# A change to a kernel

A Trainium2 kernel in raw Bass. Each change is traced through the code before it is run; then its result is given, and at the end why.

## The inputs

From the reference program:

~~~python
kernel_name = 'mk_cond_seq_d1_seqx_r4_f95b9b'
~~~

The reference program's inputs, by name, type and shape:

~~~text
x: float32 [64, 64, 256]
cond_1024: float32 [64, 256]
L0_cond_W_mod: float32 [256, 1536]
L0_cond_b_mod: float32 [1536]
L0_cond_W_qkv: float32 [256, 3072]
L0_cond_W_out: float32 [1024, 256]
L0_cond_b_out: float32 [256]
L0_cond_W1: float32 [256, 1024]
L0_cond_b1: float32 [1024]
L0_cond_W2: float32 [1024, 256]
L0_cond_b2: float32 [256]
~~~

## The kernel

This version passes the check below. Parts that the changes do not touch are left out, as marked.

~~~python
import concourse.bass as bass
from concourse import mybir
from contextlib import ExitStack
F32 = mybir.dt.float32
F32R = mybir.dt.float32r
ALU = mybir.AluOpType
ACT = mybir.ActivationFunctionType
AX = mybir.AxisListType
P = 128
BATCH, SEQ, DIM = 64, 64, 256
HEADS, DH = 16, 64
INNER = HEADS * DH
MLP = 1024
EPS = 1e-5
TILES = 2
TOK = TILES * P
NB = TOK // SEQ
STEPS = BATCH * SEQ // TOK
DC = DIM // P
PAIRS = HEADS // 2
MC = MLP // P
# ... lines 22 to 36 stand in the diff
def apart(engine, passed, count):
    if not isinstance(count, int):
        engine.sem_inc(passed, 1)
def dit_block_kernel(nc, x, cond, w_mod, b_mod, w_qkv, w_out, b_out, w1, b1, w2, b2, out):
    ctx = ExitStack()
    with ctx:
        def sb(name, shape, dt=F32):
            return ctx.enter_context(nc.sbuf_tensor(name, shape, dt))
        def sem(name):
            return ctx.enter_context(nc.semaphore(name))
# ... lines 47 to 49 left out
        wout_hi, wout_lo = (sb(f"wout_{k}", [P, PAIRS, DIM], F32R) for k in ("hi", "lo"))
        w1_hi, w1_lo = (sb(f"w1_{k}", [P, DC, MLP], F32R) for k in ("hi", "lo"))
        w2_hi, w2_lo = (sb(f"w2_{k}", [P, MC, DIM], F32R) for k in ("hi", "lo"))
# ... lines 53 to 60 stand in the diff
        h2_hi, h2_lo = (sb(f"h2_{k}", [P, DC, TOK], F32R) for k in ("hi", "lo"))
        h1 = sb("h1", [P, DC, TOK])
        h2 = sb("h2", [P, DC, TOK])
# ... lines 64 to 69 stand in the diff
        mod_t = sb("mod_t", [P, 4, DC, BATCH])
        ident = sb("ident", [P, P])
        ones = sb("ones", [1, BATCH])
# ... lines 73 to 75 left out
        stats2 = sb("stats2", [P, TILES, 6])
        mv1 = sb("mv1", [P, TILES, 2])
        mv2 = sb("mv2", [P, TILES, 2])
        rstd1 = sb("rstd1", [P, TILES])
        rstd2 = sb("rstd2", [P, TILES])
        var1 = sb("var1", [P, TILES])
        var2 = sb("var2", [P, TILES])
        row_max = sb("row_max", [P, TILES, 2, 2 * HP])
        row_sum = sb("row_sum", [P, TILES, 2, 2 * HP])
        row_inv = sb("row_inv", [P, TILES, 2, 2 * HP])
        wmod = qk[:, :, :].rearrange("p a b -> p (a b)")[:, 0:DC * 6 * DIM].rearrange("p (c n) -> p c n", c=DC)
        c_in, c_exp = x2[0:BATCH, 0, :], x2[0:BATCH, 1, :]
# ... lines 88 to 97 stand in the diff
        pt_ps = ctx.enter_context(nc.psum_tensor("probs_t_ps", [P, HALF], F32))
        av_ps = [ctx.enter_context(nc.psum_tensor(f"att{i}", [P, HALF], F32)) for i in range(2)]
        cond_in, wmod_in, consts_in = sem("cond_in"), sem("wmod_in"), sem("consts_in")
        stage_in, w_hi_made, w_lo_made = sems("stage_in", 3), sem("w_hi_made"), sem("w_lo_made")
        filled, ident_made, ones_made = sem("filled"), sem("ident_made"), sem("ones_made")
        c_exp_made, silu_step, silu_t_ps = sem("c_exp_made"), sem("silu_step"), sem("silu_t_ps")
        silu_t_made, mod_ps, mod_made, gates_made = sem("silu_t_made"), sem("mod_ps"), sem("mod_made"), sem("gates_made")
        x_in, xres_in, gate1_in, gate2_in, stored = (sem(n) for n in ("x_in", "xres_in", "gate1_in", "gate2_in", "stored"))
        s_done, v_done, pt_done, av_done = sems("s_done", 4), sems("v_done", 4), sems("pt_done", 4), sems("av_done", 4)
        ln1t_done, ln2t_done = sem("ln1t_done"), sem("ln2t_done")
        qk_done, ff1_done, ff2_done, o_done = sems("qk_done", 8), sems("ff1_done", 4), sems("ff2_done", 2), sems("o_done", 2)
        pe_passed, dve_passed = sem("pe_passed"), sem("dve_passed")
        exp_made, v_made, pt_made, att_hi_made = sems("exp_made", 4), sems("v_made", 4), sems("pt_made", 4), sems("att_hi_made", 4)
        qk_made, gelu_made = sems("qk_made", 8), sems("gelu_made", 4)
        h1_hi_made, h2_hi_made = sem("h1_hi_made"), sem("h2_hi_made")
        max_made, sub_made, sum_made, inv_made = sems("max_made", 2), sems("sub_made", 4), sems("sum_made", 2), sems("inv_made", 2)
        scaled1, scaled2, h1_lo_made, h2_lo_made = sem("scaled1"), sem("scaled2"), sem("h1_lo_made"), sem("h2_lo_made")
        stats1_made, stats2_made = sems("stats1_made", 2), sems("stats2_made", 2)
        mv1_made, mv2_made, xn1_made, xn2_made = sem("mv1_made"), sems("mv2_made", 2), sems("xn1_made", 2), sems("xn2_made", 2)
        g_hi_made, g_lo_made, att_lo_made = sems("g_hi_made", 4), sems("g_lo_made", 4), sems("att_lo_made", 4)
        o_biased, y_biased = sems("o_biased", 2), sems("y_biased", 2)
        var1_made, rstd1_made, var2_made, rstd2_made = sem("var1_made"), sem("rstd1_made"), sems("var2_made", 2), sems("rstd2_made", 2)
        norm_made, h1_made, h2_made = sems("norm_made", 4), sem("h1_made"), sem("h2_made")
        o_gated, x2_made, y_gated, y_made = sems("o_gated", 2), sems("x2_made", 2), sems("y_gated", 2), sems("y_made", 2)
# ... lines 122 to 126 left out
        def _(sp):
# ... lines 128 to 153 left out
            for i, src in enumerate(sources):
# ... lines 155 to 160 left out
                if i == 1:
# ... lines 162 to 166 left out
                    sp.dma_start(gate_rows, gates).then_inc(stored, 16)
                if i == 2:
                    load_x(1, Turn(2, 1))
            sp.wait_ge(stored, 16)
# ... lines 171 to 183 left out
            sp.wait_ge(stored, 16 * (STEPS + 1))
        @block.tensor
        def _(pe):
            drained = {}
            def three_products(ps, terms, done=None):
                n = len(terms)
                for i, (a_hi, a_lo, b_hi, b_lo) in enumerate(terms):
                    pe_mm(ps, a_hi, b_hi, i == 0, False)
                    pe_mm(ps, a_hi, b_lo, False, False)
                    last = pe_mm(ps, a_lo, b_hi, False, i == n - 1)
                if done is not None:
# ... lines 195 to 219 stand in the diff
                    pe.wait_ge(h1_lo_made, this.made)
                tok, cols = slice(t * P, (t + 1) * P), slice(2 * INNER + n * HALF, 2 * INNER + (n + 1) * HALF)
                three_products(dense[bank][:, :, :].rearrange("p a b -> p (a b)"),
# ... lines 223 to 229 stand in the diff
                for t in range(TILES):
                    for c in range(DC):
                        last = nc.tensor.transpose(dense[bank][:, c, t * P:(t + 1) * P], xn[:, t, c * P:(c + 1) * P], ident[:, :])
# ... lines 233 to 239 stand in the diff
                    pe.wait_ge(h2_lo_made, prev.made)
                for j in range(2):
                    cols = slice((2 * u + j) * P, (2 * u + j + 1) * P)
                    three_products(dense[bank][:, j, :],
                                   [(w1_hi[:, c, cols], w1_lo[:, c, cols], h2_hi[:, c, :], h2_lo[:, c, :])
# ... lines 245 to 251 stand in the diff
                    pe.wait_ge(h1_lo_made, nxt.made)
                for j in range(2):
                    cols = slice((2 * u + j) * P, (2 * u + j + 1) * P)
# ... lines 255 to 257 left out
                drained[bank] = (qk_made[u], nxt.made)
            def transpose_probs(t, half, this):
                n = 2 * t + half
                hold(pe, pt_made[(n - 1) % 4], this.before if n == 0 else this.made)
                pe.wait_ge(norm_made[n], this.made)
# ... lines 263 to 299 stand in the diff
                        pe.wait_ge(g_hi_made[u], prev.made)
                        pe.wait_ge(g_lo_made[u], prev.made)
                tok = slice(t * P, (t + 1) * P)
                three_products(dense[bank][:, 0, :],
                               [(g_hi[:, m, tok], g_lo[:, m, tok], w2_hi[:, m, :], w2_lo[:, m, :])
                                for m in range(MC)], ff2_done[t])
                drained[bank] = (y_biased[t], prev.made)
# ... lines 307 to 352 stand in the diff
            for c in range(DC):
                last = nc.tensor.transpose(s_ps[0][:, c * BATCH:(c + 1) * BATCH], silu[:, c * P:(c + 1) * P], ident[0:BATCH, 0:BATCH])
# ... lines 355 to 357 left out
            for k, section in enumerate((0, 1, 3, 4)):
                for c in range(DC):
                    cols = slice(section * DIM + c * P, section * DIM + (c + 1) * P)
# ... lines 361 to 365 left out
            for g, section in enumerate((2, 5)):
                cols = slice(section * DIM, (section + 1) * DIM)
                ps = av_ps[1][0:BATCH, g * DIM:(g + 1) * DIM]
                for kc in range(DC):
                    pe_mm(ps, silu_t[:, kc, :], wmod[:, kc, cols], kc == 0, False)
                last = pe_mm(ps, ones[:, :], bmod_row[:, cols], False, True)
# ... lines 372 to 378 stand in the diff
                project_qk(u, first)
            step(0, has_prev=False)
            with pe.Fori(1, STEPS - 1) as s:
# ... lines 382 to 388 stand in the diff
            ff2(1, last)
        @block.scalar
        def _(act):
            def copy_bank(dst, src, made):
                nc.scalar.activation(dst, src, ACT.Copy).then_inc(made, 1)
            def high_part(dst, src, whole_made, made, turn):
                act.wait_ge(whole_made, turn.made)
# ... lines 396 to 414 stand in the diff
                if u >= 2:
# ... lines 416 to 467 stand in the diff
            nc.scalar.activation(c_exp, c_in, ACT.Exp, scale=-1.0).then_inc(c_exp_made, 1)
            act.wait_ge(silu_t_ps, 1)
# ... lines 470 to 472 left out
            first = Turn(1, 0)
            targets = [wqkv_hi[:, :, 0:INNER], wqkv_hi[:, :, INNER:2 * INNER], wqkv_hi[:, :, 2 * INNER:], wout_hi, w1_hi, w2_hi]
            def split_weights(i):
                act.wait_ge(stage_in[i % 3], 16 * (i // 3 + 1))
                dst = targets[i][:, :, :]
                nc.scalar.activation(dst, stage[i % 3].rearrange("p (c n) -> p c n", c=dst.shape[1]), ACT.Copy).then_inc(w_hi_made, 1)
# ... lines 479 to 495 left out
        def _(dve):
            def heads(ap):
                return ap.rearrange("p (g k) -> p g k", k=SEQ)
            def by_row(ap):
                return ap.unsqueeze(2).to_broadcast([P, 2 * HP, SEQ])
# ... lines 501 to 523 stand in the diff
                apart(dve, dve_passed, turn.made)
                last = nc.vector.bn_aggr(mv[:, t, :], stats[:, t, :])
                if mv_done is not None:
                    last.then_inc(mv_done, 1)
            def normalise(src, t, mv, rstd, dst, made):
                nc.vector.tensor_scalar(dst[:, t, :], src[:, t, :], mv[:, t, 0:1], rstd[:, t:t + 1],
                                        ALU.subtract, ALU.mult).then_inc(made[t], 1)
# ... lines 531 to 533 left out
                    row_stats(x_ln, t, stats1, mv1, stats1_made, mv1_made if t == 1 else None, turn)
            def ln1_rows(turn):
# ... lines 536 to 546 stand in the diff
                dve.wait_ge(hi_made, turn.made)
                nc.vector.tensor_tensor(lo[:, :, :], src[:, :, :], hi[:, :, :].bitcast(F32), ALU.subtract).then_inc(made, 1)
            def split_gelu(u, prev):
                dve.wait_ge(gelu_made[u], prev.made)
                g = gelu[:, u % 2, :].rearrange("p (a b) -> p a b", a=2)
                hi, lo = g_hi[:, 2 * u:2 * u + 2, :], g_lo[:, 2 * u:2 * u + 2, :]
# ... lines 553 to 614 stand in the diff
            dve.wait_ge(silu_step, 1)
            nc.vector.reciprocal(c_exp, c_exp).then_inc(silu_step, 1)
            dve.wait_ge(silu_step, 2)
            nc.vector.tensor_tensor(silu, c_in, c_exp, ALU.mult).then_inc(silu_step, 1)
            first, second = Turn(1, 0), Turn(2, 1)
# ... lines 620 to 622 left out
            for k in range(4):
                ps = av_ps[0][:, k * DC * BATCH:(k + 1) * DC * BATCH].rearrange("p (c b) -> p c b", c=DC)
                if k in (SC1, SC2):
                    nc.vector.tensor_scalar(mod_t[:, k, :, :], ps, 1.0, None, ALU.add).then_inc(mod_made, 1)
# ... lines 627 to 633 left out
            def split_weights(i):
                dve.wait_ge(w_hi_made, i + 1)
# ... lines 636 to 642 stand in the diff
            for i in range(2, 6):
                split_weights(i)
            dve.wait_ge(consts_in, 48)
            step(0, has_prev=False)
            with dve.Fori(1, STEPS - 1) as s:
# ... lines 648 to 660 stand in the diff
                nc.gpsimd.tensor_tensor(var, mv, eps[:, 0:width], ALU.add).then_inc(var_done, 1)
                pool.wait_ge(var_done, count)
                nc.gpsimd.tensor_tensor(rstd, var, minus_half[:, 0:width], ALU.pow).then_inc(rstd_done, 1)
            def ln1_root(turn):
                pool.wait_ge(mv1_made, turn.made)
                reciprocal_root(mv1[:, :, 1], var1[:, :], rstd1[:, :], var1_made, rstd1_made, turn.made, TILES)
# ... lines 667 to 679 stand in the diff
                hv = h[:, :, :].rearrange("p c (b k) -> p c b k", b=NB)
                nc.gpsimd.tensor_tensor(hv, hv, mod_t[:, section, :, at_b].unsqueeze(3).to_broadcast([P, DC, NB, SEQ]),
                                        ALU.add).then_inc(made, 1)
            def gated_sum(t, buf, biased, gate, gated, addend, dst, made, turn):
                pool.wait_ge(biased[t], turn.made)
# ... lines 685 to 710 stand in the diff
            pool.wait_ge(filled, 3)
            nc.gpsimd.affine_select(out=ident[:, :], in_=ident[:, :], compare_op=ALU.not_equal, fill=1.0,
                                    base=0, pattern=[[-1, P]], channel_multiplier=1).then_inc(ident_made, 1)
            first = Turn(1, 0)
# ... lines 715 to 720 stand in the diff
            step(STEPS - 1, has_next=False)
            last = Turn(STEPS, STEPS - 1)
# ... lines 723 to 729 stand in the diff
    import numpy as _np
    import concourse.bacc as _bacc
# ... lines 732 to 743 left out
~~~

## The check

Each version is built for the chip and then run in the instruction-level simulator with its race detector on. The run must end, and the outputs must be finite and agree with the reference within bounds. A version can fail by a data race, a semaphore race, a deadlock, NaN or inf, wrong values, a read of memory that it has not written, or a refusal by the build. The simulator fills memory that was never written with NaN and refuses most reads of bytes that still belong to an earlier tile.

## Change 1, to the kernel above

~~~diff
--- before.py
+++ after.py
@@ -22,15 +22,21 @@
 HALF = 512
 HP = HALF // P
 SH1, SC1, SH2, SC2 = range(4)
+UNITS = ["v0", "v1", "v2", "ln2t", "v3", "ln1t", "ff1_0", "ff1_1", "ff1_2", "ff1_3", "qk0", "qk1", "qk2", "qk3",
+         "ff2_0", "qk4", "o0", "qk5", "ff2_1", "qk6", "qk7", "o1"]
+BANK = {unit: i % 3 for i, unit in enumerate(UNITS)}
 class Turn:
     def __init__(self, made, before):
         self.made, self.before = made, before
+        self.halves = None
 def turns(engine, s):
     if isinstance(s, int):
         counts = [s - 1, s, s + 1, s + 2]
     else:
         counts = [engine.snap(s - 1), s, engine.snap(s + 1), engine.snap(s + 2)]
     return [Turn(counts[i + 1], counts[i]) for i in range(3)]
+def count_halves(engine, s, this):
+    this.halves = [2 * s + 1, 2 * s + 2] if isinstance(s, int) else [engine.snap(s * 2 + 1), engine.snap(s * 2 + 2)]
 def hold(engine, sem, count):
     if not isinstance(count, int) or count > 0:
         engine.wait_ge(sem, count)
@@ -53,8 +59,8 @@
         qk = sb("qk", [P, 2 * PAIRS, TOK])
         v = sb("v", [P, TILES, INNER])
         probs = sb("probs", [P, TILES, 2, HALF])
-        pt_gelu = sb("pt_gelu", [P, 4, HALF])
-        probs_t, gelu = pt_gelu[:, 0:2, :], pt_gelu[:, 2:4, :]
+        probs_t = sb("probs_t", [P, 2, HP, 2, 2, SEQ])
+        gelu = sb("gelu", [P, 2, HALF])
         att_hi, att_lo = (sb(f"att_{k}", [P, TILES, PAIRS, P], F32R) for k in ("hi", "lo"))
         g_hi, g_lo = (sb(f"g_{k}", [P, MC, TOK], F32R) for k in ("hi", "lo"))
         h1_hi, h1_lo = (sb(f"h1_{k}", [P, DC, TOK], F32R) for k in ("hi", "lo"))
@@ -64,6 +70,7 @@
         x_ln, xn1, x_res, xn2, gate1, gate2, o_buf, x2, y_buf = (
             sb(n, [P, TILES, DIM]) for n in
             ("x_ln", "xn1", "x_res", "xn2", "gate1", "gate2", "o_buf", "x2", "y_buf"))
+        x2_last = xn1
         bout_bc = sb("bout_bc", [P, DIM])
         b2_bc = sb("b2_bc", [P, DIM])
         b1_col = sb("b1_col", [P, MC])
@@ -88,10 +95,10 @@
         silu = o_buf[0:BATCH, 0, :]
         silu_t = o_buf[:, 1, 0:DC * BATCH].rearrange("p (c b) -> p c b", c=DC)
         gates = y_buf[0:BATCH, :, :]
-        bmod_row = pt_gelu[0:1, :, :].rearrange("p a b -> p (a b)")[:, 0:6 * DIM]
+        bmod_row = probs_t[0:1].rearrange("p a i h b q -> p (a i h b q)")[:, 0:6 * DIM]
         stage = [v[:, :, :].rearrange("p t n -> p (t n)"),
                  probs[:, :, :, :].rearrange("p t a n -> p (t a n)"),
-                 pt_gelu[:, :, :].rearrange("p a n -> p (a n)")]
+                 probs_t[:].rearrange("p a i h b q -> p (a i h b q)")]
         gate_rows = nc.dram_tensor("gate_rows", (BATCH, 2, DIM), F32, kind="Internal").ap()
         dense = [ctx.enter_context(nc.psum_tensor(f"dense{i}", [P, 2, TOK], F32)) for i in range(3)]
         s_ps = [ctx.enter_context(nc.psum_tensor(f"scores{i}", [P, HALF], F32)) for i in range(2)]
@@ -195,25 +202,24 @@
                     last.then_inc(done, 1)
             def pe_mm(ps, a, b, start, stop):
                 return nc.tensor.matmul(ps, a, b, start=start, stop=stop)
-            def scores(t, this):
-                for half in range(2):
-                    hold(pe, sub_made[2 * (1 - t) + half], this.before if t == 0 else this.made)
-                    if half == 0 and t == 0:
-                        for u in range(8):
-                            pe.wait_ge(qk_made[u], this.made)
-                    apart(pe, pe_passed, this.made)
-                    for i in range(HP):
-                        pair = HP * half + i
-                        for b in range(2):
-                            tok = slice(t * P + b * SEQ, t * P + (b + 1) * SEQ)
-                            for h in range(2):
-                                rows = slice(DH * h, DH * (h + 1))
-                                last = pe_mm(s_ps[half][rows, i * P + b * SEQ:i * P + (b + 1) * SEQ],
-                                             qk[rows, pair, tok], qk[rows, PAIRS + pair, tok], True, True)
-                    last.then_inc(s_done[2 * t + half], 1)
+            def scores(t, half, this):
+                hold(pe, sub_made[2 * (1 - t) + half], this.before if t == 0 else this.made)
+                if half == 0 and t == 0:
+                    for u in range(8):
+                        pe.wait_ge(qk_made[u], this.made)
+                apart(pe, pe_passed, this.made)
+                for i in range(HP):
+                    pair = HP * half + i
+                    for b in range(2):
+                        tok = slice(t * P + b * SEQ, t * P + (b + 1) * SEQ)
+                        for h in range(2):
+                            rows = slice(DH * h, DH * (h + 1))
+                            last = pe_mm(s_ps[half][rows, i * P + b * SEQ:i * P + (b + 1) * SEQ],
+                                         qk[rows, pair, tok], qk[rows, PAIRS + pair, tok], True, True)
+                last.then_inc(s_done[2 * t + half], 1)
             def values(u, this):
                 t, n = divmod(u, 2)
-                bank = u % 3
+                bank = BANK[f"v{u}"]
                 hold(pe, *drained[bank])
                 if u == 0:
                     pe.wait_ge(h1_hi_made, this.made)
@@ -223,7 +229,8 @@
                                [(h1_hi[:, c, tok], h1_lo[:, c, tok], wqkv_hi[:, c, cols], wqkv_lo[:, c, cols])
                                 for c in range(DC)], v_done[u])
                 drained[bank] = (v_made[u], this.made)
-            def transposed(xn, bank, made, done, drain, turn):
+            def transposed(xn, unit, made, done, drain, turn):
+                bank = BANK[unit]
                 hold(pe, *drained[bank])
                 pe.wait_ge(made[0], turn.made)
                 pe.wait_ge(made[1], turn.made)
@@ -233,7 +240,7 @@
                 last.then_inc(done, 1)
                 drained[bank] = (drain, turn.made)
             def ff1(u, prev):
-                bank = u % 3
+                bank = BANK[f"ff1_{u}"]
                 hold(pe, *drained[bank])
                 if u == 0:
                     pe.wait_ge(h2_hi_made, prev.made)
@@ -245,7 +252,7 @@
                                     for c in range(DC)], ff1_done[u] if j == 1 else None)
                 drained[bank] = (gelu_made[u], prev.made)
             def project_qk(u, nxt):
-                bank = (u + 1) % 3 if u < 6 else u - 5
+                bank = BANK[f"qk{u}"]
                 hold(pe, *drained[bank])
                 if u == 0:
                     pe.wait_ge(h1_hi_made, nxt.made)
@@ -263,37 +270,32 @@
                 for i in range(HP):
                     last = nc.tensor.transpose(pt_ps[:, i * P:(i + 1) * P], probs[:, t, half, i * P:(i + 1) * P], ident[:, :])
                 last.then_inc(pt_done[n], 1)
-            def attend(t, this):
-                if t == 0:
+            def attend(t, half, this):
+                if t == 0 and half == 0:
                     for u in range(4):
                         pe.wait_ge(v_made[u], this.made)
+                hold(pe, att_lo_made[2 * (1 - t) + half], this.before if t == 0 else this.made)
+                pe.wait_ge(pt_made[2 * t + half], this.made)
+                apart(pe, pe_passed, this.made)
+                for i in range(HP):
+                    for h in range(2):
+                        head = 2 * (HP * half + i) + h
+                        last = pe_mm(av_ps[half][DH * h:DH * (h + 1), i * P:(i + 1) * P],
+                                     v[:, t, head * DH:(head + 1) * DH],
+                                     probs_t[:, half, i, h, :, :].rearrange("p b q -> p (b q)"), True, True)
+                last.then_inc(av_done[2 * t + half], 1)
+            def project_out(t, this):
+                bank = BANK[f"o{t}"]
+                hold(pe, *drained[bank])
                 for half in range(2):
-                    for b in range(2):
-                        if half == 0:
-                            hold(pe, att_lo_made[2 * (1 - t) + b], this.before if t == 0 else this.made)
-                    pe.wait_ge(pt_made[2 * t + half], this.made)
-                    apart(pe, pe_passed, this.made)
-                    for pair in range(HP * half, HP * (half + 1)):
-                        for b in range(2):
-                            keys = slice(SEQ * b, SEQ * (b + 1))
-                            for h in range(2):
-                                head, col = 2 * pair + h, (pair % HP) * P + h * SEQ
-                                last = pe_mm(av_ps[b][DH * h:DH * (h + 1), pair * SEQ:(pair + 1) * SEQ],
-                                             v[keys, t, head * DH:(head + 1) * DH], probs_t[keys, half, col:col + SEQ], True, True)
-                            if half == 1 and pair == PAIRS - 1:
-                                last.then_inc(av_done[2 * t + b], 1)
-            def project_out(t, this):
-                bank = 0
-                hold(pe, *drained[bank])
-                for b in range(2):
-                    pe.wait_ge(att_hi_made[2 * t + b], this.made)
-                    pe.wait_ge(att_lo_made[2 * t + b], this.made)
+                    pe.wait_ge(att_hi_made[2 * t + half], this.made)
+                    pe.wait_ge(att_lo_made[2 * t + half], this.made)
                 three_products(dense[bank][:, 0, :],
                                [(att_hi[:, t, c, :], att_lo[:, t, c, :], wout_hi[:, c, :], wout_lo[:, c, :])
                                 for c in range(PAIRS)], o_done[t])
                 drained[bank] = (o_biased[t], this.made)
             def ff2(t, prev):
-                bank = 1 + t
+                bank = BANK[f"ff2_{t}"]
                 hold(pe, *drained[bank])
                 if t == 0:
                     for u in range(4):
@@ -307,46 +309,63 @@
             def step(s, has_prev=True, has_next=True):
                 prev, this, nxt = turns(pe, s)
                 if has_prev:
-                    drained[0] = (o_biased[1], prev.made)
-                    drained[1], drained[2] = (qk_made[6], this.made), (qk_made[7], this.made)
-                scores(0, this)
+                    drained[BANK["o1"]] = (o_biased[1], prev.made)
+                    drained[BANK["qk6"]], drained[BANK["qk7"]] = (qk_made[6], this.made), (qk_made[7], this.made)
+                scores(0, 0, this)
                 if not has_prev:
                     pe.wait_ge(w_hi_made, 6)
                     pe.wait_ge(w_lo_made, 6)
-                for u in range(4):
-                    values(u, this)
-                if has_prev:
-                    transposed(xn2, 1, xn2_made, ln2t_done, scaled2, prev)
-                scores(1, this)
-                if has_next:
-                    transposed(xn1, 2, xn1_made, ln1t_done, scaled1, nxt)
-                if has_prev:
-                    for u in range(4):
-                        ff1(u, prev)
+                values(0, this)
+                scores(0, 1, this)
+                values(1, this)
+                values(2, this)
+                if has_prev:
+                    transposed(xn2, "ln2t", xn2_made, ln2t_done, scaled2, prev)
+                values(3, this)
+                scores(1, 0, this)
+                if has_next:
+                    transposed(xn1, "ln1t", xn1_made, ln1t_done, scaled1, nxt)
+                scores(1, 1, this)
+                if has_prev:
+                    ff1(0, prev)
+                    ff1(1, prev)
                 transpose_probs(0, 0, this)
+                if has_prev:
+                    ff1(2, prev)
                 transpose_probs(0, 1, this)
+                if has_prev:
+                    ff1(3, prev)
+                else:
+                    pe.wait_ge(filled, 5)
                 if has_next:
                     project_qk(0, nxt)
+                attend(0, 0, this)
+                if has_next:
                     project_qk(1, nxt)
-                attend(0, this)
+                attend(0, 1, this)
                 if has_next:
                     project_qk(2, nxt)
+                transpose_probs(1, 0, this)
+                if has_next:
                     project_qk(3, nxt)
-                transpose_probs(1, 0, this)
+                transpose_probs(1, 1, this)
+                if has_prev and has_next:
+                    ff2(0, prev)
+                attend(1, 0, this)
                 if has_next:
                     project_qk(4, nxt)
-                transpose_probs(1, 1, this)
+                project_out(0, this)
+                attend(1, 1, this)
                 if has_next:
                     project_qk(5, nxt)
-                if has_prev:
-                    ff2(0, prev)
-                    ff2(1, prev)
-                project_out(0, this)
-                attend(1, this)
-                if has_next:
+                    if has_prev:
+                        ff2(1, prev)
                     project_qk(6, nxt)
                     project_qk(7, nxt)
                 project_out(1, this)
+                if not has_next:
+                    ff2(0, prev)
+                    ff2(1, prev)
             pe.wait_ge(ident_made, 1)
             pe.wait_ge(ones_made, 1)
             pe.wait_ge(silu_step, 3)
@@ -372,7 +391,7 @@
             last.then_inc(mod_ps, 1)
             first = Turn(1, 0)
             drained.update({b: (mod_ps, 0) for b in range(3)})
-            transposed(xn1, 2, xn1_made, ln1t_done, scaled1, first)
+            transposed(xn1, "ln1t", xn1_made, ln1t_done, scaled1, first)
             pe.wait_ge(w_hi_made, 2)
             pe.wait_ge(w_lo_made, 2)
             for u in range(8):
@@ -382,7 +401,7 @@
                 step(s)
             step(STEPS - 1, has_next=False)
             last = Turn(STEPS, STEPS - 1)
-            transposed(xn2, 1, xn2_made, ln2t_done, scaled2, last)
+            transposed(xn2, "ln2t", xn2_made, ln2t_done, scaled2, last)
             for u in range(4):
                 ff1(u, last)
             ff2(0, last)
@@ -396,19 +415,18 @@
                 nc.scalar.activation(dst[:, :, :], src[:, :, :], ACT.Copy).then_inc(made, 1)
             def flat(ps):
                 return ps[:, :, :].rearrange("p a b -> p (a b)")
-            def exps(t, this):
-                for half in range(2):
-                    n = 2 * t + half
-                    act.wait_ge(sub_made[n], this.made)
-                    e = probs[:, t, half, :]
-                    nc.scalar.activation(e, e, ACT.Exp, scale=DH ** -0.5).then_inc(exp_made[n], 1)
+            def exp(t, half, this):
+                n = 2 * t + half
+                act.wait_ge(sub_made[n], this.made)
+                e = probs[:, t, half, :]
+                nc.scalar.activation(e, e, ACT.Exp, scale=DH ** -0.5).then_inc(exp_made[n], 1)
             def take_v(u, this):
                 act.wait_ge(v_done[u], this.made)
                 t, n = divmod(u, 2)
-                copy_bank(v[:, t, n * HALF:(n + 1) * HALF], flat(dense[u % 3]), v_made[u])
+                copy_bank(v[:, t, n * HALF:(n + 1) * HALF], flat(dense[BANK[f"v{u}"]]), v_made[u])
             def take_qk(u, nxt):
                 act.wait_ge(qk_done[u], nxt.made)
-                bank = (u + 1) % 3 if u < 6 else u - 5
+                bank = BANK[f"qk{u}"]
                 copy_bank(qk[:, 2 * u:2 * u + 2, :], dense[bank][:, :, :], qk_made[u])
             def gelus(u, prev):
                 act.wait_ge(ff1_done[u], prev.made)
@@ -416,52 +434,66 @@
                     act.wait_ge(g_lo_made[u - 2], prev.made)
                 for j in range(2):
                     m = 2 * u + j
-                    last = nc.scalar.activation(gelu[:, u % 2, j * TOK:(j + 1) * TOK], dense[u % 3][:, j, :], ACT.Gelu,
+                    last = nc.scalar.activation(gelu[:, u % 2, j * TOK:(j + 1) * TOK], dense[BANK[f"ff1_{u}"]][:, j, :], ACT.Gelu,
                                                 bias=b1_col[:, m:m + 1])
                 last.then_inc(gelu_made[u], 1)
             def take_pt(t, half, this):
                 n = 2 * t + half
                 act.wait_ge(pt_done[n], this.made)
-                copy_bank(probs_t[:, half, :], pt_ps[:, :], pt_made[n])
-            def att_high(t, this):
                 for b in range(2):
-                    n = 2 * t + b
-                    act.wait_ge(av_done[n], this.made)
-                    copy_bank(att_hi[:, t, :, SEQ * b:SEQ * (b + 1)], av_ps[b][:, :].rearrange("p (i q) -> p i q", i=PAIRS),
-                              att_hi_made[n])
+                    rows = slice(SEQ * b, SEQ * (b + 1))
+                    last = nc.scalar.activation(probs_t[rows, half, :, :, b, :],
+                                                pt_ps[rows, :].rearrange("p (i h q) -> p i h q", i=HP, h=2), ACT.Copy)
+                last.then_inc(pt_made[n], 1)
+            def att_high(t, half, this):
+                n = 2 * t + half
+                act.wait_ge(av_done[n], this.made)
+                copy_bank(att_hi[:, t, HP * half:HP * (half + 1), :], av_ps[half][:, :].rearrange("p (i q) -> p i q", i=HP),
+                          att_hi_made[n])
             def step(s, has_prev=True, has_next=True):
                 prev, this, nxt = turns(act, s)
                 if not has_prev:
                     act.wait_ge(w_lo_made, 6)
                 take_v(0, this)
-                exps(0, this)
-                for u in range(1, 4):
-                    take_v(u, this)
+                exp(0, 0, this)
+                take_v(1, this)
+                exp(0, 1, this)
+                take_v(2, this)
+                take_v(3, this)
                 if has_prev:
                     high_part(h2_hi, h2, h2_made, h2_hi_made, prev)
-                exps(1, this)
+                exp(1, 0, this)
+                exp(1, 1, this)
+                if has_prev:
+                    gelus(0, prev)
                 if has_next:
                     high_part(h1_hi, h1, h1_made, h1_hi_made, nxt)
                 if has_prev:
-                    for u in range(4):
-                        gelus(u, prev)
+                    gelus(1, prev)
                 take_pt(0, 0, this)
+                if has_prev:
+                    gelus(2, prev)
                 take_pt(0, 1, this)
+                if has_prev:
+                    gelus(3, prev)
                 if has_next:
                     take_qk(0, nxt)
+                att_high(0, 0, this)
+                if has_next:
                     take_qk(1, nxt)
-                att_high(0, this)
+                att_high(0, 1, this)
                 if has_next:
                     take_qk(2, nxt)
+                take_pt(1, 0, this)
+                if has_next:
                     take_qk(3, nxt)
-                take_pt(1, 0, this)
+                take_pt(1, 1, this)
+                att_high(1, 0, this)
                 if has_next:
                     take_qk(4, nxt)
-                take_pt(1, 1, this)
+                att_high(1, 1, this)
                 if has_next:
                     take_qk(5, nxt)
-                att_high(1, this)
-                if has_next:
                     take_qk(6, nxt)
                     take_qk(7, nxt)
             act.wait_ge(cond_in, 16)
@@ -501,23 +533,18 @@
             def maxima(t, half, this):
                 n = 2 * t + half
                 dve.wait_ge(s_done[n], this.made)
-                last = nc.vector.tensor_reduce(row_max[:, t, half, :], heads(s_ps[half][:, :]), AX.X, ALU.max)
-                if half == 1:
-                    last.then_inc(max_made[t], 1)
+                nc.vector.tensor_reduce(row_max[:, t, half, :], heads(s_ps[half][:, :]), AX.X, ALU.max).then_inc(max_made[t], 1)
             def subtract(t, half, this):
                 n = 2 * t + half
-                if half == 0:
-                    dve.wait_ge(max_made[t], this.made)
+                dve.wait_ge(max_made[t], this.halves[half])
                 nc.vector.tensor_tensor(heads(probs[:, t, half, :]), heads(s_ps[half][:, :]), by_row(row_max[:, t, half, :]),
                                         ALU.subtract).then_inc(sub_made[n], 1)
-            def sums(t, this):
-                for half in range(2):
-                    n = 2 * t + half
-                    dve.wait_ge(exp_made[n], this.made)
-                    last = nc.vector.tensor_reduce(row_sum[:, t, half, :], heads(probs[:, t, half, :]), AX.X, ALU.add)
-                last.then_inc(sum_made[t], 1)
-                dve.wait_ge(sum_made[t], this.made)
-                nc.vector.reciprocal(row_inv[:, t, :, :], row_sum[:, t, :, :]).then_inc(inv_made[t], 1)
+            def sums(t, half, this):
+                n = 2 * t + half
+                dve.wait_ge(exp_made[n], this.made)
+                nc.vector.tensor_reduce(row_sum[:, t, half, :], heads(probs[:, t, half, :]), AX.X, ALU.add).then_inc(sum_made[t], 1)
+                dve.wait_ge(sum_made[t], this.halves[half])
+                nc.vector.reciprocal(row_inv[:, t, half, :], row_sum[:, t, half, :]).then_inc(inv_made[t], 1)
             def row_stats(src, t, stats, mv, stats_made, mv_done, turn):
                 nc.vector.bn_stats(stats[:, t, :], src[:, t, :]).then_inc(stats_made[t], 1)
                 dve.wait_ge(stats_made[t], turn.made)
@@ -536,11 +563,11 @@
                 dve.wait_ge(rstd1_made, turn.made)
                 for t in range(TILES):
                     normalise(x_ln, t, mv1, rstd1, xn1, xn1_made)
-            def scale(bank, section, h, done, made, d, turn):
+            def scale(unit, section, h, done, made, d, turn):
                 dve.wait_ge(done, turn.made)
                 at_b = slice(d * NB, (d + 1) * NB) if isinstance(d, int) else bass.ds(d * NB, NB)
                 nc.vector.tensor_tensor(h[:, :, :].rearrange("p c (b k) -> p c b k", b=NB),
-                                        dense[bank][:, :, :].rearrange("p c (b k) -> p c b k", b=NB),
+                                        dense[BANK[unit]][:, :, :].rearrange("p c (b k) -> p c b k", b=NB),
                                         mod_t[:, section, :, at_b].unsqueeze(3).to_broadcast([P, DC, NB, SEQ]),
                                         ALU.mult).then_inc(made, 1)
             def low_part(lo, src, hi, hi_made, made, turn):
@@ -553,62 +580,83 @@
                 nc.vector.tensor_copy(hi, g).then_inc(g_hi_made[u], 1)
                 dve.wait_ge(g_hi_made[u], prev.made)
                 nc.vector.tensor_tensor(lo, g, hi.bitcast(F32), ALU.subtract).then_inc(g_lo_made[u], 1)
-            def att_low(t, this):
-                for b in range(2):
-                    n = 2 * t + b
-                    dve.wait_ge(att_hi_made[n], this.made)
-                    cols = slice(SEQ * b, SEQ * (b + 1))
-                    nc.vector.tensor_tensor(att_lo[:, t, :, cols], av_ps[b][:, :].rearrange("p (i q) -> p i q", i=PAIRS),
-                                            att_hi[:, t, :, cols].bitcast(F32), ALU.subtract).then_inc(att_lo_made[n], 1)
-            def add_bias(t, bank, done, bias, dst, made, turn):
+            def att_low(t, half, this):
+                n = 2 * t + half
+                dve.wait_ge(att_hi_made[n], this.made)
+                pairs = slice(HP * half, HP * (half + 1))
+                nc.vector.tensor_tensor(att_lo[:, t, pairs, :], av_ps[half][:, :].rearrange("p (i q) -> p i q", i=HP),
+                                        att_hi[:, t, pairs, :].bitcast(F32), ALU.subtract).then_inc(att_lo_made[n], 1)
+            def add_bias(t, unit, done, bias, dst, made, turn):
                 dve.wait_ge(done[t], turn.made)
-                nc.vector.tensor_tensor(dst[:, t, :], dense[bank][:, 0, :], bias[:, :], ALU.add).then_inc(made[t], 1)
-            def ln2_stats(t, this):
+                nc.vector.tensor_tensor(dst[:, t, :], dense[BANK[unit]][:, 0, :], bias[:, :], ALU.add).then_inc(made[t], 1)
+            def ln2_stats(t, this, rows=x2):
                 dve.wait_ge(x2_made[t], this.made)
-                row_stats(x2, t, stats2, mv2, stats2_made, mv2_made[t], this)
-            def ln2_rows(t, this):
+                row_stats(rows, t, stats2, mv2, stats2_made, mv2_made[t], this)
+            def ln2_rows(t, this, rows=x2):
                 dve.wait_ge(rstd2_made[t], this.made)
-                normalise(x2, t, mv2, rstd2, xn2, xn2_made)
+                normalise(rows, t, mv2, rstd2, xn2, xn2_made)
+            def project_biased(t, this):
+                add_bias(t, f"o{t}", o_done, bout_bc, o_buf, o_biased, this)
+            def mlp_biased(t, prev, stores):
+                if t == 0:
+                    dve.wait_ge(stored, stores)
+                add_bias(t, f"ff2_{t}", ff2_done, b2_bc, y_buf, y_biased, prev)
             def step(s, has_prev=True, has_next=True):
                 prev, this, nxt = turns(dve, s)
+                count_halves(dve, s, this)
                 fixed = isinstance(s, int)
+                stores = 16 * s if fixed else dve.snap(s * 16)
                 maxima(0, 0, this)
+                if has_prev:
+                    ln2_stats(1, prev)
+                subtract(0, 0, this)
+                if has_prev:
+                    ln2_rows(1, prev)
                 maxima(0, 1, this)
-                subtract(0, 0, this)
                 subtract(0, 1, this)
                 if has_next:
                     ln1_stats(None, nxt, 16 * (s + 2) if fixed else dve.snap(s * 16 + 32))
-                sums(0, this)
+                sums(0, 0, this)
+                if has_prev:
+                    scale("ln2t", SC2, h2, ln2t_done, scaled2, s - 1 if fixed else dve.snap(s - 1), prev)
+                sums(0, 1, this)
                 if has_next:
                     ln1_rows(nxt)
                 if has_prev:
-                    scale(1, SC2, h2, ln2t_done, scaled2, s - 1 if fixed else dve.snap(s - 1), prev)
+                    low_part(h2_lo, h2, h2_hi, h2_hi_made, h2_lo_made, prev)
                 maxima(1, 0, this)
-                if has_prev:
-                    low_part(h2_lo, h2, h2_hi, h2_hi_made, h2_lo_made, prev)
+                subtract(1, 0, this)
+                if has_next:
+                    scale("ln1t", SC1, h1, ln1t_done, scaled1, s + 1 if fixed else dve.snap(s + 1), nxt)
                 maxima(1, 1, this)
-                subtract(1, 0, this)
                 subtract(1, 1, this)
-                if has_next:
-                    scale(2, SC1, h1, ln1t_done, scaled1, s + 1 if fixed else dve.snap(s + 1), nxt)
-                sums(1, this)
+                sums(1, 0, this)
+                if has_prev:
+                    split_gelu(0, prev)
                 if has_next:
                     low_part(h1_lo, h1, h1_hi, h1_hi_made, h1_lo_made, nxt)
-                if has_prev:
-                    for u in range(4):
+                sums(1, 1, this)
+                if has_prev:
+                    for u in range(1, 4):
                         split_gelu(u, prev)
-                att_low(0, this)
-                if has_prev:
-                    dve.wait_ge(stored, 16 * s if fixed else dve.snap(s * 16))
-                    add_bias(0, 1, ff2_done, b2_bc, y_buf, y_biased, prev)
-                    add_bias(1, 2, ff2_done, b2_bc, y_buf, y_biased, prev)
-                add_bias(0, 0, o_done, bout_bc, o_buf, o_biased, this)
-                att_low(1, this)
-                ln2_stats(0, this)
-                ln2_rows(0, this)
-                add_bias(1, 0, o_done, bout_bc, o_buf, o_biased, this)
-                ln2_stats(1, this)
-                ln2_rows(1, this)
+                att_low(0, 0, this)
+                att_low(0, 1, this)
+                if has_prev and has_next:
+                    mlp_biased(0, prev, stores)
+                att_low(1, 0, this)
+                project_biased(0, this)
+                att_low(1, 1, this)
+                new_x2 = x2 if has_next else x2_last
+                ln2_stats(0, this, new_x2)
+                ln2_rows(0, this, new_x2)
+                if has_prev and has_next:
+                    mlp_biased(1, prev, stores)
+                project_biased(1, this)
+                if not has_next:
+                    ln2_stats(1, this, new_x2)
+                    ln2_rows(1, this, new_x2)
+                    mlp_biased(0, prev, stores)
+                    mlp_biased(1, prev, stores)
             nc.vector.memset(ones[:, :], 1.0).then_inc(ones_made, 1)
             dve.wait_ge(c_exp_made, 1)
             nc.vector.tensor_scalar(c_exp, c_exp, 1.0, None, ALU.add).then_inc(silu_step, 1)
@@ -636,7 +684,7 @@
                 hi, lo = (w[:, :, :] for w in targets[i])
                 nc.vector.tensor_tensor(lo, stage[i % 3].rearrange("p (c n) -> p c n", c=hi.shape[1]), hi.bitcast(F32),
                                         ALU.subtract).then_inc(w_lo_made, 1)
-            scale(2, SC1, h1, ln1t_done, scaled1, 0, first)
+            scale("ln1t", SC1, h1, ln1t_done, scaled1, 0, first)
             split_weights(0)
             split_weights(1)
             low_part(h1_lo, h1, h1_hi, h1_hi_made, h1_lo_made, first)
@@ -648,13 +696,12 @@
                 step(s)
             step(STEPS - 1, has_next=False)
             last = Turn(STEPS, STEPS - 1)
-            scale(1, SC2, h2, ln2t_done, scaled2, STEPS - 1, last)
+            scale("ln2t", SC2, h2, ln2t_done, scaled2, STEPS - 1, last)
             low_part(h2_lo, h2, h2_hi, h2_hi_made, h2_lo_made, last)
             for u in range(4):
                 split_gelu(u, last)
-            dve.wait_ge(stored, 16 * STEPS)
-            add_bias(0, 1, ff2_done, b2_bc, y_buf, y_biased, last)
-            add_bias(1, 2, ff2_done, b2_bc, y_buf, y_biased, last)
+            mlp_biased(0, last, 16 * STEPS)
+            mlp_biased(1, last, 16 * STEPS)
         @block.gpsimd
         def _(pool):
             def reciprocal_root(mv, var, rstd, var_done, rstd_done, count, width):
@@ -667,13 +714,11 @@
             def ln2_root(t, turn):
                 pool.wait_ge(mv2_made[t], turn.made)
                 reciprocal_root(mv2[:, t, 1:2], var2[:, t:t + 1], rstd2[:, t:t + 1], var2_made[t], rstd2_made[t], turn.made, 1)
-            def normalise_probs(t, this):
-                pool.wait_ge(inv_made[t], this.made)
-                for half in range(2):
-                    n = 2 * t + half
-                    e = probs[:, t, half, :].rearrange("p (g k) -> p g k", k=SEQ)
-                    nc.gpsimd.tensor_tensor(e, e, row_inv[:, t, half, :].unsqueeze(2).to_broadcast([P, 2 * HP, SEQ]),
-                                            ALU.mult).then_inc(norm_made[n], 1)
+            def normalise_probs(t, half, this):
+                pool.wait_ge(inv_made[t], this.halves[half])
+                e = probs[:, t, half, :].rearrange("p (g k) -> p g k", k=SEQ)
+                nc.gpsimd.tensor_tensor(e, e, row_inv[:, t, half, :].unsqueeze(2).to_broadcast([P, 2 * HP, SEQ]),
+                                        ALU.mult).then_inc(norm_made[2 * t + half], 1)
             def shift(section, h, scaled, made, d, turn):
                 pool.wait_ge(scaled, turn.made)
                 at_b = slice(d * NB, (d + 1) * NB) if isinstance(d, int) else bass.ds(d * NB, NB)
@@ -685,26 +730,42 @@
                 nc.gpsimd.tensor_tensor(buf[:, t, :], buf[:, t, :], gate[:, t, :], ALU.mult).then_inc(gated[t], 1)
                 pool.wait_ge(gated[t], turn.made)
                 nc.gpsimd.tensor_tensor(dst[:, t, :], buf[:, t, :], addend[:, t, :], ALU.add).then_inc(made[t], 1)
+            def mlp_sum(t, turn, rows=x2):
+                gated_sum(t, y_buf, y_biased, gate2, y_gated, rows, y_buf, y_made, turn)
+            def attention_sum(t, turn, rows=x2):
+                gated_sum(t, o_buf, o_biased, gate1, o_gated, x_res, rows, x2_made, turn)
             def step(s, has_prev=True, has_next=True):
                 prev, this, nxt = turns(pool, s)
+                count_halves(pool, s, this)
                 fixed = isinstance(s, int)
+                if has_prev:
+                    ln2_root(1, prev)
                 if has_next:
                     ln1_root(nxt)
-                normalise_probs(0, this)
+                normalise_probs(0, 0, this)
                 if has_prev:
                     shift(SH2, h2, scaled2, h2_made, s - 1 if fixed else pool.snap(s - 1), prev)
+                normalise_probs(0, 1, this)
                 if has_next:
                     shift(SH1, h1, scaled1, h1_made, s + 1 if fixed else pool.snap(s + 1), nxt)
-                normalise_probs(1, this)
+                normalise_probs(1, 0, this)
+                normalise_probs(1, 1, this)
                 if has_prev:
                     pool.wait_ge(gate2_in, 32 * s if fixed else pool.snap(s * 32))
-                    for t in range(TILES):
-                        gated_sum(t, y_buf, y_biased, gate2, y_gated, x2, y_buf, y_made, prev)
+                if has_prev and has_next:
+                    mlp_sum(0, prev)
                 pool.wait_ge(gate1_in, 32 * (s + 1) if fixed else pool.snap(s * 32 + 32))
                 pool.wait_ge(xres_in, 16 * (s + 1) if fixed else pool.snap(s * 16 + 16))
-                for t in range(TILES):
-                    gated_sum(t, o_buf, o_biased, gate1, o_gated, x_res, x2, x2_made, this)
-                    ln2_root(t, this)
+                new_x2 = x2 if has_next else x2_last
+                attention_sum(0, this, new_x2)
+                ln2_root(0, this)
+                if has_prev and has_next:
+                    mlp_sum(1, prev)
+                attention_sum(1, this, new_x2)
+                if not has_next:
+                    ln2_root(1, this)
+                    mlp_sum(0, prev)
+                    mlp_sum(1, prev)
             nc.gpsimd.memset(ident[:, :], 0.0).then_inc(filled, 1)
             nc.gpsimd.memset(minus_half[:, :], -0.5).then_inc(filled, 1)
             nc.gpsimd.memset(eps[:, :], EPS).then_inc(filled, 1)
@@ -715,6 +776,10 @@
             ln1_root(first)
             pool.wait_ge(mod_made, 4)
             shift(SH1, h1, scaled1, h1_made, 0, first)
+            pool.wait_ge(w_lo_made, 6)
+            for b in range(2):
+                nc.gpsimd.memset(probs_t[SEQ * b:SEQ * (b + 1), :, :, :, 1 - b, :], 0.0).then_inc(filled, 1)
+            pool.wait_ge(filled, 5)
             step(0, has_prev=False)
             with pool.Fori(1, STEPS - 1) as s:
                 step(s)
@@ -723,7 +788,7 @@
             shift(SH2, h2, scaled2, h2_made, STEPS - 1, last)
             pool.wait_ge(gate2_in, 32 * STEPS)
             for t in range(TILES):
-                gated_sum(t, y_buf, y_biased, gate2, y_gated, x2, y_buf, y_made, last)
+                mlp_sum(t, last, x2_last)
 _INS = ['x', 'cond_1024', 'L0_cond_W_mod', 'L0_cond_b_mod', 'L0_cond_W_qkv', 'L0_cond_W_out', 'L0_cond_b_out',
         'L0_cond_W1', 'L0_cond_b1', 'L0_cond_W2', 'L0_cond_b2']
 def kernel(**inputs):
~~~

### Trace

1. Hunks in order.
- UNITS/BANK give dense banks by index mod 3. `count_halves` adds counts 2s+1 and 2s+2.
- `probs_t` becomes [P,2,4,2,2,64], `gelu` becomes its own tensor, `x2_last = xn1`, and `bmod_row` and `stage[2]` move onto `probs_t`.
- PE: `scores` and `attend` are split by half, `attend` uses all 128 keys, banks come from BANK, and the step order changes.
- ACT: `exp`, `take_pt` and `att_high` are per half, in a new order.
- DVE: `max_made`, `sum_made` and `inv_made` now rise twice per step. Tile 1's LN2 moves into the next step, and the last step uses `x2_last`.
- Pool: `normalise_probs` per half, two memsets raising `filled` to 5, interleaved sums.

2. Space. Bytes per partition: wqkv 49152, wout 16384, w1 16384, w2 16384 (98304); qk 16384, v 8192, probs 8192, probs_t 8192, gelu 4096 (143360); att 16384, g 16384, split h1/h2 8192, h1/h2 4096 (188416); nine row buffers 18432, bout/b2 2048, b1 32, mod_t 2048, ident 512, ones 256 (211744). Small statistics add about 560, giving roughly 212304, or about 212512 if each is rounded to 32 bytes. The Trainium skill on SBUF gives 224 − 16, about 208 KiB. It fits narrowly, with wqkv's two parts and eps/minus_half inferred because their lines are left out.

3. Is `probs_t` large enough for its aliases? 2·4·2·2·64 = 2048 floats, as the old `pt_gelu` had. `bmod_row` takes 1536 of them.

4. Block-diagonal layout. Scores put (h, q) on partitions and (i, b, k) on columns. Transposing each 128-column block gives partitions (b, k) and columns (i, h, q). `take_pt` reads `"p (i h q) -> p i h q"` and writes `probs_t[rows, half, :, :, b, :]`, shape [64,4,2,64] on both sides. Starts are partitions 0 and 64. `attend` multiplies v[128 keys, 64] by [128, (b q)=128]. Rows of the other b must be zero.

5. Who writes those zeros? `memset(probs_t[SEQ * b:SEQ * (b + 1), :, :, :, 1 - b, :], 0.0)`, after `pool.wait_ge(w_lo_made, 6)`, so stage reads are over. `take_pt` only writes index b, so the zeros survive every step. PE runs `pe.wait_ge(filled, 5)` in step 0 before `attend(0, 0)`. ACT's writes follow `norm_made`, which Pool issues after its own `wait_ge(filled, 5)`. Free dims are 2,4,2,64, four pairs, and the memory is SBUF, legal for Pool.

6. Could `take_pt(1, 0)` overwrite `probs_t[:, 0]` under `attend(0, 0)`? PE issues attend(0,0), then transpose_probs(1,0). The Trainium skill on TensorE says matmuls complete in program order, so `pt_done[2]` implies that attend ended. Next step's transpose_probs(0,0) likewise follows attend(1,1).

7. Attention output. `av_ps[half]` holds (h,d) by (i, b q), copied to `att_hi[:, t, HP*half:HP*(half+1), :]` as [128,4,128]. PE's rewrite holds `att_lo_made[2*(1-t)+half]`; DVE's `att_low` itself waits for ACT's `att_hi_made`. Neither order nor indices disagree, so there is no bank collision.

8. Banks. v0 0, v1 1, v2 2, ln2t 0, v3 1, ln1t 2, ff1 0,1,2,0, qk0..3 1,2,0,1, ff2_0 2, qk4 0, o0 1, qk5 2, ff2_1 0, qk6 1, qk7 2, o1 0. PE's middle order equals UNITS. At loop entry bank 0 waits `o_biased[1]`, banks 1 and 2 wait `qk_made[6]` and `[7]`. Step 0 without ff1/ff2 leaves the recorded drains right: o0 holds qk3, qk6 holds o0, o1 holds qk4. Last step: o0 after gelu 1, o1 after gelu 3, ff2_0 after gelu 2, ff2_1 after `o_biased[1]`. The tail's ln2t then holds `y_biased[1]`.

9. Half counts. Step 0: after half 0 `max_made[t]` is 1, half 1 makes 2; waits 1 and 2. Step 7: 15 and 16. Step 15: 31 and 32. All increments come from one DVE queue in order, and no other wait uses the old count. `sum_made` and `inv_made` run alike, and Pool calls `count_halves` too.

10. Middle-trip deadlock? DVE's `ln2_stats(1, prev)` needs `x2_made[1]` from the end of Pool's preceding step; `ln2_rows(1, prev)` needs Pool's first item, `ln2_root(1, prev)`. PE's ln2t then runs, v3 follows, and ACT's `take_v(3)` waits only for that. `gelus(3)` needs `g_lo_made[1]`, after sums(1,1), whose exp ACT already issued. PE's qk5 holds `y_biased[0]`, which needs ff2_0, earlier on PE. qk6 needs `o_biased[0]`, issued after att_low(1,0), from attend(1,0), earlier. o1 needs `y_biased[1]`; DVE reaches it after ln2_rows(0), which needs Pool's attention_sum(0), after mlp_sum(0), both fed already. No cycle among these four queues.

11. Last trip: DVE issues project_biased(1), LN2 of tile 1, then mlp_biased(0) and (1). Pool issues attention_sum(1), ln2_root(1), then both MLP sums. PE issues o1 before ff2. The orders agree. The store wait is 16·15 there, 256 in the tail: one gate store plus 15 outputs.

12. Does SP still feed that order? Its per-step lines are left out, so whether a gate1 or x_res load sits behind `y_made` cannot be read. Nothing printed shows such a cycle.

13. Is `xn1` free for `x2_last`? Its last PE reader is step 14's ln1t. Pool passed `scaled1` for that in its shift, and DVE raised it after `ln1t_done`. In step 15 no `ln1_rows` runs. `mlp_sum(t, prev)` still reads x2 from step 14, and the tail reads `x2_last`. In middle trips each `mlp_sum(t, prev)` precedes `attention_sum(t, this)` on Pool, and the latter's own `pool.wait_ge(gated[t], turn.made)`, ahead of its write of x2, covers that earlier read, so x2 is read before it is replaced.

14. Other reuse. High-part h1 follows ln1t, which follows v3, so `values` has finished reading. xn2[0] is rewritten after DVE waited `ln2t_done`. o_buf[1] is rewritten after `x2_made[1]` of the previous step. g_hi is rewritten after ff1, behind ff2 on PE. row_inv is rewritten after an exp that ACT issues behind the earlier `take_pt`, which implies `norm_made`.

15. Weighing: no fault was found. The riskiest new access is PE's full-height read of `probs_t`, closed by `pe.wait_ge(filled, 5)` and the `w_lo_made` wait before the memsets. The hidden SP order and the thin SBUF margin remain as doubts. The forecast is a pass.

Verdict before the run: it passes the check (chance of passing: 82 in 100).

### Result

The version passed the check.

## Why change 1 passed

A near version failed with a data race:

~~~text
RaceCondition: Serialization hazard (Pool instruction with Q7 core 0 writing SBUF partitions 64-79 then Pool instruction with Q7 core 4 writing SBUF partitions 64-79): the earlier instruction is Pool instruction #14 and engine Pool is only synchronized with Pool instructions through #12 when the current instruction issues; two Q7 cores both reading, or both writing, the same 16 SBUF partitions at the same time can corrupt data and hang the Pool engine (seen on trn2 hardware). Make the Pool engine wait for the earlier instruction's completion before it issues the current one.
Earlier instruction:
[cut]
~~~

From that version to this one (the hunks that bear on the fault; 6 others are left out):

~~~diff
--- before.py
+++ after.py
@@ -777,4 +780,5 @@
             for b in range(2):
                 nc.gpsimd.memset(probs_t[SEQ * b:SEQ * (b + 1), :, :, :, 1 - b, :], 0.0).then_inc(filled, 1)
+            pool.wait_ge(filled, 5)
             step(0, has_prev=False)
             with pool.Fori(1, STEPS - 1) as s:
~~~

The riskiest place is on Pool, between the second new memset and step 0's first instruction. That memset starts at `SEQ * b`, partition 64 for b = 1. Since a Pool instruction's cores are counted from its operand's start partition, core 0 writes partitions 64-79. An instruction over all 128 partitions from 0 uses core 4 there.

After the memsets, step 0 begins with `ln1_root(nxt)`, whose add writes `var1[:, :]`. Its `pool.wait_ge(mv1_made, turn.made)` tracks DVE and says nothing about the memset. `pool.wait_ge(filled, 5)` supplies the order: three earlier memsets plus these two make 5.

The near version has both memsets but not that wait. Its message names core 0, then core 4, both writing 64-79. The earlier instruction #14 is likely the b = 1 memset and the later one likely the add in `ln1_root`; the instruction text is cut.

The preceding full-height `shift` is covered already. `pool.wait_ge(w_lo_made, 6)` passes only after DVE's `low_part` waited for `h1_hi_made`, and ACT raises that after `h1_made`.

The deciding rule, two writing cores on the same 16 partitions, comes from the message. The Trainium skill's GPSIMD page supports its basis: consecutive Pool instructions are no barrier between Q7 cores.

On a chip. No chip run of this version is shown, and a pass in the simulator leaves that open.

The trace in hindsight. Step 5 came nearest: it quoted Pool's "own `wait_ge(filled, 5)`", but used it only to order the zeros before ACT's copies. The hazard between Pool's own cores, start 64 against start 0, was never examined, so the real protection was noticed without its purpose.



The bank list, the half counts (15 and 16 at step 7, 31 and 32 at step 15), the store waits of 240 and 256, and the 211744-byte subtotal all recount. Step 2 inferred wqkv, eps and minus_half from left-out lines, and step 12 left SP's order open. The pass settles that the build fits and that SP's order does not deadlock in the simulator.

To carry over. When a Pool instruction starting at a partition other than 0 is added beside full-height Pool instructions, count the Q7 cores of each from its own start. Where different cores write the same 16 partitions, look for a Pool wait on the earlier instruction's completion.
